# A change to a kernel

A Trainium2 kernel in Tile. Each change is traced through the code before it is run; then its result is given, and at the end why.

## The inputs

From the reference program:

~~~python
kernel_name = 'mk_conv_preact_d2_conv_nhwc192_2ff76a'
~~~

The reference program's inputs, by name, type and shape:

~~~text
x: float32 [4, 64, 64, 192]
L0_conv_in_proj_weight: float32 [768, 192]
L0_conv_out_proj_weight: float32 [192, 384]
L0_conv_x_proj_weight: float32 [4, 44, 384]
L0_conv_dt_projs_weight: float32 [4, 384, 12]
L0_conv_dt_projs_bias: float32 [4, 384]
L0_conv_A_logs: float32 [1536, 16]
L0_conv_Ds: float32 [1536]
L0_conv_out_norm_weight: float32 [384]
L0_conv_out_norm_bias: float32 [384]
L1_conv_W_in: float32 [192, 768]
L1_conv_conv_w: float32 [384, 1, 3, 3]
L1_conv_conv_b: float32 [384]
L1_conv_W_x: float32 [384, 44]
L1_conv_W_dt: float32 [12, 384]
L1_conv_b_dt: float32 [384]
L1_conv_A_log: float32 [384, 16]
L1_conv_D_param: float32 [384]
L1_conv_W_out: float32 [384, 192]
L1_conv_gamma: float32 [384]
L1_conv_beta: float32 [384]
~~~

## The kernel

This version passes the check below. Parts that the changes do not touch are left out, as marked.

~~~python
import math
from contextlib import ExitStack
import numpy as np
import concourse.bass as bass
import concourse.tile as tile
from concourse import mybir
from concourse._compat import with_exitstack
F32 = mybir.dt.float32
AF = mybir.ActivationFunctionType
ALU = mybir.AluOpType
NB, HW, CH = 4, 64, 192
L = HW * HW
DI, NS, DR, KD = 384, 16, 12, 4
ND = DI // 128
CB, NC2 = 96, 2
LC = 512
NCH = L // LC
NG = 2
NXD = DR + 2 * NS
NX = 64
NJ = LC // 128
SEG = 128
# ... lines 23 to 25 left out
RW = 30
PART = 4
NR = -(-L // RW)
HALF = 64
ND2 = 2 * DI
W = NB * DI
SHIFT = 2.5
REACH = 118.0
# ... lines 34 to 38 left out
class Layer:
    def __init__(self, tc, ctx, consts, second, w, scratch, alive=None):
# ... lines 41 to 43 left out
        self.ident, self.group, self.onesm, self.one = consts
        self.xg_dram, self.bc_pool = scratch
        self.n_xp = 1 if second else KD
        wp = ctx.enter_context(tc.tile_pool(name=f"w{second:d}", bufs=1))
# ... lines 48 to 52 left out
        self.w_dt = load("w_dt", [DR, self.n_xp, DI])
# ... lines 54 to 78 left out
    def run(self, src, dst):
        tc = self.tc
        with tc.tile_pool(name="u", bufs=1) as pu:
            self.u = pu.tile([128, ND, L], F32, name="u")
            self.project(src)
            with tc.tile_pool(name="y", bufs=1) as py:
# ... lines 85 to 173 left out
    def scans(self):
        nc, tc, second = self.tc.nc, self.tc, self.second
        with ExitStack() as ctx:
# ... lines 177 to 199 left out
            def prepare(k, c, first):
# ... lines 201 to 212 left out
                w = pv.tile([128, ND, LC], F32, name="cum", bufs=2 if second else 1)
                for d in range(ND):
# ... lines 215 to 218 left out
                    bias = self.b_dt[:, ws, d : d + 1]
# ... lines 220 to 230 left out
                if second:
                    cum = w
# ... lines 233 to 242 left out
                    if short:
                        end = pv.tile([128, ND, 1], F32, name="end")
                        nc.vector.tensor_mul(end, last(cum, k), self.A_max.unsqueeze(2))
                        top = pv.tile([128, 1], F32, name="top")
# ... lines 247 to 257 left out
            for at, (k, c, first) in enumerate(items):
                ws = 0 if second else k
                dt, dtu, cum, rows = ready
                yp = [ps_y.tile([128, LC], F32, name="yp") for _ in range(ND)]
                for g in range(NS // NG):
# ... lines 263 to 274 left out
                    if second:
                        for i in range(NG):
                            n = g * NG + i
                            for d in range(ND):
                                nc.scalar.activation(
# ... lines 280 to 282 left out
                                    bias=self.ln_q,
                                    scale=self.A[:, ws, d, n : n + 1],
# ... lines 285 to 322 left out
    def finish(self, src, dst):
        nc, tc = self.tc.nc, self.tc
        with ExitStack() as ctx:
# ... lines 326 to 332 left out
            for t in range(NCH):
# ... lines 334 to 338 left out
                yt = self.y[:, :, t * LC : (t + 1) * LC]
# ... lines 340 to 371 left out
class Stage:
    def norm(self, src, pl, ps, pt):
# ... lines 374 to 376 left out
        for t in range(NCH):
            xl = pl.tile([128, LC // 128, CH], F32, name="xl")
            nc.sync.dma_start(xl, src[t * LC : (t + 1) * LC, :].rearrange("(j p) c -> p j c", p=128))
            for i in range(NC2):
# ... lines 381 to 383 left out
                nc.scalar.copy(xT[:, i, t * LC : (t + 1) * LC], tp)
# ... lines 385 to 399 left out
        nc.scalar.activation(rs, rs, AF.Sqrt, bias=self.gn_eps[:CB])
# ... lines 401 to 413 left out
        nc.vector.tensor_scalar_mul(self.bias, bp, -1.0)
# ... lines 415 to 424 left out
    def load_y(self, y, t, py, pl, pos):
        yt = py.tile([128, NJ, DI], F32, name="yt")
        self.tc.nc.sync.dma_start(yt, pos(y, t))
        return yt
# ... lines 429 to 437 left out
    def finish_steps(self, batches, sbuf, banks, pc):
        nc = self.tc.nc
        py, pz, pl, ps, pw = sbuf
# ... lines 441 to 444 left out
        def start(y):
            r = [[self.load_y(y, t, py, pl, pos)] for t in range(NCH)]
            for lo, hi in ((0, 2), (2, NCH)):
# ... lines 448 to 456 left out
                nc.scalar.activation(rs, mv[:, :, 1], AF.Sqrt, bias=self.ln_eps)
                nc.vector.reciprocal(rs, rs)
                off = ps.tile([128, n], F32, name=f"off{lo}")
                nc.vector.scalar_tensor_tensor(off, mv[:, :, 0], -1.0, rs, ALU.mult, ALU.mult)
                for t in range(lo, hi):
                    part = slice((t - lo) * NJ, (t - lo + 1) * NJ)
                    r[t] += [rs[:, part], off[:, part]]
# ... lines 464 to 469 left out
        def gated(zg, yt, rs, off):
            for j in range(NJ):
                part = yt[:, j, :]
                nc.scalar.activation(part, part, AF.Identity, scale=rs[:, j : j + 1], bias=off[:, j : j + 1])
            v = pw.tile([128, ND, LC], F32, name="v")
            for d in range(ND):
                vp = pm.tile([128, LC], F32, name="vp")
                for j in range(NJ):
                    nc.tensor.transpose(
                        vp[:, j * 128 : (j + 1) * 128], yt[:, j, d * 128 : (d + 1) * 128], self.ident
                    )
                nc.scalar.activation(
                    v[:, d, :], vp, AF.Identity, bias=self.beta[:, d : d + 1], scale=self.gamma[:, d : d + 1]
# ... lines 483 to 515 left out
class FirstLayer(Stage):
    def __init__(self, tc, ctx, consts, w, dram, good):
        nc = tc.nc
        self.tc, self.w = tc, w
        self.ident, self.group, self.one = consts
        self.good = good
        self.uT, self.bc, self.xd, self.y_row, self.y_col, self.carry, self.zeros = dram
        wp = ctx.enter_context(tc.tile_pool(name="wf", bufs=1))
# ... lines 524 to 529 left out
        self.w_dt = load("w_dtk", [128, DI])
        self.masks = load("masks", [128, 2, HALF])
        self.hold = load("hold", [128, 2])
        self.late = load("late", [128, NS // 2])
# ... lines 534 to 536 left out
        nc.vector.memset(self.ln_eps, 1e-6)
        self.gn_eps = wp.tile([128, 1], F32, name="gn_eps_f")
        nc.vector.memset(self.gn_eps, GN_EPS)
        self.shift = {}
        for by in (1.0, -1.0, -NS):
            self.shift[by] = wp.tile([128, 1], F32, name=f"shift_{len(self.shift)}")
            nc.vector.memset(self.shift[by], by * SHIFT)
# ... lines 544 to 550 stand in the diff
        nc.vector.tensor_scalar_mul(self.tri, self.tri, a_col)
        self.dsum = wp.tile([128, DI], F32, name="dsum_f")
        with tc.tile_pool(name="d4", bufs=1) as pd:
            d4 = pd.tile([128, KD, DI], F32, name="d4")
            nc.sync.dma_start(d4, w["D_rows"].partition_broadcast(128))
            nc.vector.tensor_add(self.dsum, d4[:, 0, :], d4[:, 1, :])
            nc.vector.tensor_add(self.dsum, self.dsum, d4[:, 2, :])
# ... lines 558 to 568 left out
            nc.vector.tensor_scalar(a_log, a_log, 1e-12, None, ALU.is_le)
            top = pd.tile([128, 1], F32, name="a_top")
            nc.vector.tensor_reduce(top, a_log.rearrange("p k d n -> p (k d n)"), mybir.AxisListType.X, ALU.min)
            nc.vector.tensor_tensor(self.good, self.good, top, ALU.min)
            z = pd.tile([128, W], F32, name="z")
            nc.vector.memset(z, 0.0)
            nc.sync.dma_start(self.zeros, z[:RW])
            near = L // 2 // RW * RW
            nc.sync.dma_start(self.y_col[near : L - near], z[: L - 2 * near].rearrange("p (b e) -> p b e", b=NB))
            for t in self.carry:
                nc.sync.dma_start(t, z[:, : 4 * W // 64])
# ... lines 580 to 584 left out
    def load_y(self, y, t, py, pl, pos):
        nc = self.tc.nc
        yt = py.tile([128, NJ, DI], F32, name="yt")
        nc.sync.dma_start(yt, pos(y[0], t))
# ... lines 589 to 593 left out
        nc.gpsimd.tensor_tensor(yt, yt, yc, ALU.add)
        return yt
    def inspect(self, var, ps):
        nc = self.tc.nc
        n = var.shape[1]
        ok = ps.tile([128, n], F32, name=f"ok{n}")
        nc.vector.tensor_scalar(ok, var, 3.0e38, None, ALU.is_le)
        low = ps.tile([128, 1], F32, name="low")
        nc.vector.tensor_reduce(low, ok, mybir.AxisListType.X, ALU.min)
        nc.vector.tensor_tensor(self.good, self.good, low, ALU.min)
    def reach(self):
# ... lines 605 to 612 stand in the diff
        with ExitStack() as ctx:
            pool = lambda name, bufs, **k: ctx.enter_context(tc.tile_pool(name=name, bufs=bufs, **k))
            px, pl, ps, p2, p1 = pool("xT", 2), pool("ld", 3), pool("st", 2), pool("pp2", 2), pool("pp1", 1)
            pm = pool("pm", 3, space=bass.MemoryType.PSUM)
            pt = pool("pt", 2, space=bass.MemoryType.PSUM)
            pq = pool("pq", 2, space=bass.MemoryType.PSUM)
            pb = pool("pb", 1, space=bass.MemoryType.PSUM)
            rows = LC // HW
            def normed(src):
                self.xT = px.tile([CB, NC2, L], F32, name="xT")
                self.w_in = ps.tile([CB, NC2, 2 * DI], F32, name="w_in")
                self.bias = ps.tile([128, 2 * ND], F32, name="bias")
                self.norm(src, pl, ps, pt)
                return self.xT, self.w_in, self.bias
            ready = normed(srcs[0])
            for b, gate in enumerate(gates):
                xT, w_in, bias = ready
                xw = p1.tile([128, L], F32, name="xw")
# ... lines 631 to 633 left out
                for t in range(NCH):
                    if t == NCH // 2 and b + 1 < NB:
                        ready = normed(srcs[b + 1])
                    at = slice(t * LC, (t + 1) * LC)
                    spread = lambda a: a[at].rearrange("(j p) e -> p j e", p=128)
                    u = p2.tile([128, ND, LC], F32, name="u")
                    for e in range(ND):
                        nc.scalar.activation(u[:, e, :], in_proj(e, t), AF.Identity, bias=bias[:, e : e + 1])
                    ut = p2.tile([128, NJ, DI], F32, name="ut")
                    du = p2.tile([128, NJ, DI], F32, name="du")
                    for j in range(NJ):
                        part = slice(j * 128, (j + 1) * 128)
                        q = pq.tile([128, DI], F32, name="q")
                        for e in range(ND):
                            nc.tensor.transpose(q[:, e * 128 : (e + 1) * 128], u[:, e, part], self.ident)
                        nc.scalar.copy(ut[:, j, :], q)
                        nc.vector.tensor_mul(du[:, j, :], q, self.dsum)
                    nc.sync.dma_start(spread(self.uT[:, b, :]), ut)
                    nc.sync.dma_start(spread(self.y_row[:, b, :]), du)
# ... lines 653 to 657 left out
                    bt = p2.tile([64, LC], F32, name="bt")
# ... lines 659 to 664 left out
                    xh = p2.tile([32, LC], F32, name="xh")
# ... lines 666 to 668 left out
                    zg = p2.tile([128, ND, LC], F32, name="zg")
                    for e in range(ND):
                        nc.scalar.activation(zg[:, e, :], in_proj(ND + e, t), AF.Identity, bias=bias[:, ND + e : ND + e + 1])
# ... lines 672 to 674 left out
    def scans(self):
        nc, tc = self.tc.nc, self.tc
        with ExitStack() as ctx:
            pool = lambda name, bufs, **k: ctx.enter_context(tc.tile_pool(name=name, bufs=bufs, **k))
            p1, p2, p3 = pool("b1", 1), pool("b2", 2), pool("b3", 3)
            p_x, p_b = pool("bx", 7), pool("bb", 3)
            ps_a = pool("psa", 1, space=bass.MemoryType.PSUM)
            ps_f = pool("psf", 1, space=bass.MemoryType.PSUM)
            ps_p = pool("psp", 1, space=bass.MemoryType.PSUM)
            ps_o = pool("pso", 1, space=bass.MemoryType.PSUM)
            ident, minus, masks, tri = self.ident, self.minus, self.masks, self.tri
            N = NR * NS
            SMALL = 4 * W // 64
            sets = lambda t: t.rearrange("p (b e) -> p b e", b=NB)
            cols = lambda i: slice(i * DI, (i + 1) * DI)
            wide = lambda i: slice(i * LC, (i + 1) * LC)
            half = lambda i: slice(i * HALF, (i + 1) * HALF)
            top = lambda k: k // 2 * HALF + k % 2 * RW
# ... lines 693 to 698 stand in the diff
            ut = p1.tile([128, W], F32, name="ut")
            yold = p1.tile([128, W], F32, name="yold")
            nc.vector.memset(ut, 0.0)
            nc.vector.memset(yold, 0.0)
            at_b = [p1.tile([2 * NB, NS, 128], F32, name=f"at_b{i}") for i in range(2)]
            for t in at_b:
                nc.sync.dma_start(t, self.w["at_b"])
            at_c = [p1.tile([2 * NB, NS, HALF], F32, name=f"at_c{i}") for i in range(2)]
            for t in at_c:
                nc.vector.memset(t, 1.0)
            own = p1.tile([2 * NB, NB], F32, name="own")
            nc.sync.dma_start(own, self.w["own"])
# ... lines 711 to 721 left out
                    yield row, lo, m
                    row, lo, n = row + m, lo + m, n - m
            def place(dram, k, lo, n):
                if k % 2 == 0:
                    return dram[lo : lo + n]
                return dram.rearrange("(h w) b e -> w h b e", w=HW)[lo // HW, lo % HW : lo % HW + n]
            class Round:
                def __init__(self, r):
                    self.r = r
                def load_xd(self):
                    for i, k in enumerate((0, 2, 1, 3)):
                        row, lo, n = block(k, self.r)
                        at = k // 2 * HALF + k % 2 * (DR + 1)
                        of = xd_dram[i * DR : (i + 1) * DR, :, lo : lo + n]
                        row += k % 2 * RW
                        nc.sync.dma_start(xd[at : at + DR, :, row : row + n], of)
                def load_u(self):
                    for k in range(KD):
                        for row, lo, n in runs(k, self.r, RW, k % 2 == 1):
                            row += top(k)
                            nc.sync.dma_start(sets(ut)[row : row + n], place(uT, k, lo, n))
                def load_bc(self):
                    for i, k in enumerate((0, 2, 1, 3)):
                        row, lo, n = block(k, self.r)
                        at = i * 2 * NS
                        a, to = k // 2, k % 2 * RW + row
                        b = slice(a * NB, (a + 1) * NB)
# ... lines 749 to 759 stand in the diff
                    for n, (w, t) in enumerate(terms):
                        for a in range(2):
                            for b in range(2):
                                nc.tensor.matmul(
                                    self.m[half(b), a, :DI],
                                    w(a, 2 * b + j),
                                    t(a, 2 * b + j),
                                    start=start and n == 0,
                                    stop=stop and n == len(terms) - 1,
                                    skip_group_check=True,
                                )
                def v(self, j):
                    mine = lambda a: slice(a * HALF, a * HALF + 2 * (DR + 1))
                    self.swap(j, [(lambda a, b: xd[mine(a), b, :], lambda a, b: w_dt[mine(a), :])])
                def parts(self, j):
                    if j == 0:
                        self.e = p1.tile([128, W], F32, name="e")
                        self.up = p1.tile([128, W], F32, name="up")
                    nc.scalar.activation(paired(self.e, j), self.m[:, :, :DI], AF.Abs)
                    nc.scalar.activation(paired(self.up, j), self.m[:, :, :DI], AF.Relu)
                def exp(self):
                    nc.scalar.activation(self.e, self.e, AF.Exp, scale=-1.0)
                def log(self):
                    self.l = p1.tile([128, W], F32, name="l", tag="l")
                    nc.scalar.activation(self.l, self.e, AF.Ln, bias=one)
                def plus(self):
                    self.d = p1.tile([128, W], F32, name="d")
# ... lines 787 to 796 stand in the diff
                    nc.vector.tensor_mul(paired(self.dtu, j), self.m[:, :, :DI], paired(ut, j))
                def keep_dt(self, j):
# ... lines 799 to 836 stand in the diff
                        row, lo, n = block(k, r)
                        for c in range(2):
                            at = c * HALF + k % 2 * RW
                            to = yold[at : at + RW, k // 2 * ND2 : (k // 2 + 1) * ND2]
                            if k > 1 and r == MIDDLE:
                                nc.sync.dma_start(to, zeros[:, :ND2])
                            elif k % 2 == 0 or r >= MIDDLE:
                                nc.sync.dma_start(
# ... lines 845 to 861 stand in the diff
                        for c in range(2):
                            at = c * HALF + k % 2 * RW + row
                            of = self.y[at : at + n, k // 2 * ND2 : (k // 2 + 1) * ND2]
                            of = of.rearrange("p (j e) -> p j e", j=2)
                            to = (y_row, y_col)[k % 2][lo : lo + n, 2 * c : 2 * c + 2]
                            if k > 1 and self.r == MIDDLE:
                                nc.gpsimd.dma_start(to, of, accum_op=ALU.add)
                            else:
# ... lines 870 to 892 stand in the diff
            AHEAD = 6
            LEAD = 33
            rounds = [Round(r) for r in range(NR)]
            plan = {}
            for it in rounds:
                for at, engine, f in it.steps():
# ... lines 899 to 902 left out
            xs, bs, outs, sxs, small, back = {}, {}, {}, {}, {}, {}
            of = lambda s: rounds[s // NS]
            def narrow(to, t, c):
                nc.sync.dma_start(to[half(c)], end(t, c))
            def carry_in(s):
                n = state(s)
                v = carry[(n - 1) // 2].rearrange("(c p q r k) f -> p r q c (k f)", c=2, p=2, q=2, r=2)
                for r in range(2):
                    to = xs[s][r * HALF + 2 * RW : r * HALF + 2 * RW + 2].rearrange("q (c f) -> q c f", c=2)
                    nc.sync.dma_start(to, v[n % 2, r])
            def keep_end(s, j):
                if j == 0:
                    sxs[s] = p3.tile([128, W], F32, name="sx")
                nc.scalar.copy(paired(sxs[s], j), accs[j][:, :, :DI])
            def shrink(s):
                small[s] = p3.tile([128, SMALL], F32, name="small")
                for c in range(2):
                    narrow(small[s], sxs[s], c)
# ... lines 921 to 927 stand in the diff
                nc.sync.dma_start(carry[(state(s) - 1) // 2], back[s])
            def outer(s):
                outs[s] = ps_o.tile([128, LC], F32, name="o")
                cs, p = of(s).cs, of(s).r % 2
                for h in range(2):
                    n = state(s) - 1 - h
                    at = slice(h * NB * HALF, (h + 1) * NB * HALF)
                    nc.tensor.matmul(
                        outs[s][:, at], at_b[p][:, n, :], cs[:, n % PART].rearrange("q b l -> q (b l)"),
                        start=True, stop=True, skip_group_check=True,
                    )
            def cut_b(s):
                bs[s] = p_b.tile([128, 2, NB, HALF], F32, name="b")
                o = outs[s].rearrange("p (h b l) -> p h b l", h=2, b=NB)
                nc.vector.tensor_tensor(bs[s], o, bc(masks, 2, NB), ALU.mult)
            def grown(s, engine):
                it = of(s)
                if s not in xs:
                    xs[s] = p_x.tile([128, W], F32, name="x")
                if s % NS == 0:
                    if engine is nc.gpsimd:
                        for i in (1, 2, 0):
                            engine.tensor_tensor(xs[s][:, wide(i)], it.dtu[:, wide(i)], it.g[:, wide(i)], ALU.mult)
                    return
                part = slice(0, LC) if engine is nc.vector else slice(LC, W)
                f = it.f0 if engine is nc.vector else it.f
                engine.tensor_tensor(xs[s][:, part], xs[s - 1][:, part], f, ALU.mult)
            def mix(s, j):
                for r in range(2):
                    for c in range(2):
                        b = 2 * c + j
                        nc.tensor.matmul(
                            accs[j][half(c), r, :DI], bs[s - s % 2][half(r), s % 2, b, :], xs[s][half(r), cols(b)],
# ... lines 961 to 969 stand in the diff
                for s in range(-LEAD, N + 6):
                    on = lambda q: 0 <= q < N
                    pair = lambda q: on(q) and state(q) % 2 == 1
                    if pair(s - 1):
                        shrink(s - 1)
                    if pair(s - 5):
                        carry_out(s - 5)
                    if on(s + AHEAD - 2):
                        carry_in(s + AHEAD - 2)
                    planned(s, "sp")
# ... lines 980 to 985 left out
                    if on(s + AHEAD):
# ... lines 987 to 990 left out
                    if on(s):
                        for j in range(2):
                            weigh(s, j)
                    if on(s + AHEAD):
                        grown(s + AHEAD, nc.vector)
                    if on(s + 2) and s % 2 == 0:
                        cut_b(s + 2)
# ... lines 998 to 1011 stand in the diff
        if dram is not None:
            shapes = {"dt": [128, ND, LC], "cum": [128, ND, LC], "dtuT": [128, NJ, DI], "bT": [128, NJ, NS]}
            shapes["rows"] = [NS, LC]
            self.dram = {n: dram.tile(shape, F32, name=f"{n}_{name}") for n, shape in shapes.items()}
    def shapes(self):
        nb = self.width // 128
        return {"dt": [128, ND, self.width], "cum": [128, ND, self.width], "dtuT": [128, nb, DI], "bT": [128, nb, NS]}
    def pieces(self, name, t):
        if self.whole is None:
            return [(t, self.dram[name])]
        of, n, r = self.whole.dram[name], self.width // KD, []
        if name in ("dt", "cum"):
            to = t.rearrange("p d (h k w) -> p d h k w", h=2, w=n)
            of = of.rearrange("p d (h k w) -> p d h k w", h=2, w=SEG)
            for d in range(ND):
                for h in range(2):
                    r.append((to[:, d, h], of[:, d, h, :, h * (SEG - n) : h * (SEG - n) + n]))
            return r
        for k in range(KD):
            block, at = divmod(k * n, 128)
            lo = 0 if k < 2 else SEG - n
            r.append((t[at : at + n, block, :], of[lo : lo + n, k, :]))
        return r
    def c_pieces(self, lo, hi, t):
# ... lines 1036 to 1038 left out
        to = t.rearrange("p (h n k w) -> p h n k w", h=2, n=hi - lo, k=2)
        of = self.whole.dram["rows"][lo:hi, :].rearrange("n (h k w) -> h k n w", h=2, w=SEG)
        at = lambda h: slice(h * (SEG - n), h * (SEG - n) + n)
        return [(to[:, h, :, k, :], of[h, k][:, at(h)]) for h in range(2) for k in range(2)]
def halves(t):
    return t.rearrange("... (h w) -> ... h w", h=2)
def scan_add(nc, to, a, b, first, backward):
    along = (lambda v: v[:, ::-1]) if backward else (lambda v: v)
    nc.vector.tensor_tensor_scan(along(to), along(a), along(b), first, ALU.mult, ALU.add)
class SecondLayer(Stage):
    CLASSES = ((0, 1, 2 * SEG), (1, 4, SEG), (4, 8, SEG // 2), (8, 16, SEG // 4))
    def __init__(self, tc, ctx, consts, w, dram, alive):
        nc = tc.nc
        self.tc, self.w, self.alive, self.dram = tc, w, alive, dram
        self.ident, self.group, self.one = consts
        wp = ctx.enter_context(tc.tile_pool(name="ws", bufs=1))
# ... lines 1055 to 1059 left out
        self.w_dt = load("w_dtb", [DR + 1, 1, DI])
# ... lines 1061 to 1065 left out
        nc.scalar.activation(self.A, self.A, AF.Exp)
# ... lines 1067 to 1070 left out
        for i, (lo, hi, _) in enumerate(self.CLASSES):
            nc.vector.tensor_reduce(self.A_max[:, i], self.A[:, 0, :, lo:hi], mybir.AxisListType.X, ALU.max)
# ... lines 1073 to 1083 left out
        for at in (0, SEG, 3 * SEG - 1, 4 * SEG - 1):
# ... lines 1085 to 1087 left out
        nc.vector.tensor_scalar_mul(self.d4, d[:, 0, :], float(KD))
# ... lines 1089 to 1098 left out
    def project(self, batches):
        nc, tc = self.tc.nc, self.tc
        with ExitStack() as ctx:
# ... lines 1102 to 1108 left out
            half = NCH // 2
            def normed(src):
                self.xT = px.tile([CB, NC2, L], F32, name="xT")
                self.w_in = ps.tile([CB, NC2, 2 * DI], F32, name="w_in")
                self.bias = ps.tile([128, 2 * ND], F32, name="bias")
                self.norm(src, pl, ps, pt)
                return self.xT, self.w_in, self.bias
            ready = normed(batches[0][0])
            for b, (_, y, gate, uc_dram) in enumerate(batches):
                xT, w_in, bias = ready
# ... lines 1119 to 1122 left out
                for e in range(ND):
# ... lines 1124 to 1128 left out
                    for t in range(NCH):
                        nc.scalar.activation(
                            pad[:, 1 + t * rows : 1 + (t + 1) * rows, 1 : 1 + HW],
                            in_proj(e, t).rearrange("p (h w) -> p h w", w=HW),
                            AF.Identity,
                            bias=bias[:, e : e + 1],
                        )
                    for q in range(2):
                        nh = half * rows
                        acc = pa.tile([128, nh, HW], F32, name="acc")
                        part = lambda tap: pad[:, q * nh + tap // 3 : q * nh + tap // 3 + nh, tap % 3 : tap % 3 + HW]
                        weight = lambda tap: self.cw[:, e, tap : tap + 1]
                        u = pu.tile([128, nh, HW], F32, name="u")
                        nc.scalar.activation(acc, part(0), AF.Identity, scale=weight(0))
                        for tap in range(1, 9):
                            nc.vector.scalar_tensor_tensor(acc, part(tap), weight(tap), acc, ALU.mult, ALU.add)
                        nc.scalar.activation(u, acc, AF.Silu, bias=self.cb[:, e : e + 1])
                        wide = u.rearrange("p h w -> p w h")
                        n = SEG // HW
                        for r in range(2):
                            k, row = (0, r * n) if q == 0 else (2, nh - (r + 1) * n)
                            to = uc[:, r, e, k * SEG : (k + 1) * SEG].rearrange("p (h w) -> p h w", w=HW)
                            nc.scalar.copy(to, u[:, row : row + n, :])
                            for k, col in ((1, r * n), (3, HW - (r + 1) * n)):
                                to = uc[:, r, e, k * SEG : (k + 1) * SEG].rearrange("p (w h) -> p w h", h=HW)
                                nc.scalar.copy(to[:, :, q * nh : (q + 1) * nh], wide[:, col : col + n, :])
                        nc.scalar.activation(acc, u, AF.Identity, scale=self.d4[:, e : e + 1])
                        flat = acc.rearrange("p h w -> p (h w)")
                        for t in range(half):
                            dq = pq.tile([128, NJ, 128], F32, name="dq")
                            for j in range(NJ):
                                at = t * LC + j * 128
                                nc.tensor.transpose(dq[:, j, :], flat[:, at : at + 128], self.ident)
                            du = pl.tile([128, NJ, 128], F32, name="du")
                            nc.scalar.copy(du, dq)
                            at = (q * half + t) * LC
# ... lines 1165 to 1174 left out
    def prepare(self, ucs, batches):
        nc, tc = self.tc.nc, self.tc
        with ExitStack() as ctx:
            pool = lambda name, bufs, **k: ctx.enter_context(tc.tile_pool(name=name, bufs=bufs, **k))
            p2, p3 = pool("q2", 2), pool("q3", 3)
# ... lines 1180 to 1182 left out
            ident = self.ident
# ... lines 1184 to 1211 left out
            def sums(dt, before):
                cum = p3.tile([128, ND, LC], F32, name="cum")
                for d in range(ND):
                    for k in range(KD) if before is not None else range(2):
                        w = SEG if before is not None else LC // 2
                        part = slice(k * w, (k + 1) * w)
                        if before is None:
                            scan_add(nc, cum[:, d, part], self.keep[:, part], dt[:, d, part], 0.0, k == 1)
                        else:
                            one = self.one.to_broadcast([128, SEG])
                            scan_add(nc, cum[:, d, part], one, dt[:, d, part], ends(before, d, k), k >= 2)
                return cum
            def test(cum, r):
                for i, (_, _, n) in enumerate(self.CLASSES):
# ... lines 1226 to 1232 left out
                    top = p2.tile([128, 1], F32, name="top")
# ... lines 1234 to 1267 left out
    def scans(self, batches, ys):
        nc, tc = self.tc.nc, self.tc
        with ExitStack() as ctx:
            pool = lambda name, bufs, **k: ctx.enter_context(tc.tile_pool(name=name, bufs=bufs, **k))
            p1, p2, p3, p4, p5 = (pool(f"s{b}", b) for b in (1, 2, 3, 4, 5))
# ... lines 1273 to 1275 left out
            ident = self.ident
            LAG = 2
            HALF = LC // 2
# ... lines 1279 to 1283 left out
            N, PER = len(flat), len(flat) // len(batches)
# ... lines 1285 to 1290 left out
            sg, xTs, xs, as_, hs, cs, ends = {}, {}, {}, {}, {}, {}, {}
            each = lambda states: [(i, n, HALF // len(states)) for i, n in enumerate(states)]
            def by_state(g, of, to, func, scale=1.0, bias=0.0):
# ... lines 1294 to 1306 left out
                A = self.A if scale == 1.0 else self.A_half
                for i, n in enumerate(states):
                    for d in range(ND):
                        nc.scalar.activation(
# ... lines 1311 to 1313 left out
                            scale=A[:, 0, d, n : n + 1],
                            bias=bias,
# ... lines 1316 to 1322 left out
            def blocks(g):
# ... lines 1324 to 1327 left out
                of = lambda b: (b, states[0]) if it.width == LC else (b // 2, states[b % 2])
# ... lines 1329 to 1334 left out
            def c_rows(g):
                it, states, _ = flat[g]
                cs[g] = p3.tile([128, LC], F32, name="bct")
# ... lines 1338 to 1397 left out
            def end_y(b):
                y = p1.tile([128, NJ, DI], F32, name="ytm")
                for i in range(ND):
                    to = y.rearrange("p j e -> p (j e)")[:, i * LC : (i + 1) * LC]
                    (nc.scalar.copy if i == 1 else nc.vector.tensor_copy)(to, yp[i])
                stores.extend(store(y, b, 0))
# ... lines 1404 to 1465 left out
def two_layer_vmamba(ctx: ExitStack, tc, x, out, ident, group, w0, w1):
    nc = tc.nc
    cp = ctx.enter_context(tc.tile_pool(name="const", bufs=1))
    dr = ctx.enter_context(tc.tile_pool(name="dram", bufs=1, space=bass.MemoryType.DRAM))
    bc_pool = ctx.enter_context(tc.tile_pool(name="rows", bufs=4, space=bass.MemoryType.DRAM))
    ident_t = cp.tile([128, 128], F32, name="ident")
# ... lines 1472 to 1476 left out
    one = cp.tile([128, 1], F32, name="one")
# ... lines 1478 to 1492 left out
            dr.tile([RW, W], F32, name="zeros"),
# ... lines 1494 to 1503 left out
        top = cp.tile([1, 2], F32, name="top_all")
# ... lines 1505 to 1560 left out
    at = {0: 0, 2: DR, 1: 32, 3: 32 + DR}
# ... lines 1562 to 1566 left out
    one = np.zeros((NX, 1), np.float32)
    one[DR] = 1
    rows = lambda k: k // 2 * HALF + k % 2 * (DR + 1)
    cols = lambda k: k // 2 * HALF + k % 2 * RW
# ... lines 1571 to 1576 left out
        own, last = slice(cols(k), cols(k) + RW), k // 2 * HALF + 2 * RW + k % 2
        tri = np.tri(RW, dtype=np.float32)
# ... lines 1579 to 1582 left out
    masks, hold = np.zeros((128, 2, HALF), np.float32), np.ones((128, 2), np.float32)
    for k in range(KD):
        last = k // 2 * HALF + 2 * RW + k % 2
        own = slice(cols(k), cols(k) + RW)
# ... lines 1587 to 1590 left out
        hold[last] = hold[last + 2] = [1, 0]
        at_b[k // 2 * NB : (k // 2 + 1) * NB, :, last] = 1
    pairs = np.arange(NS // 2)
    late = [np.broadcast_to(-SHIFT * (2 * pairs + 2 - q), (32, NS // 2)) for q in range(2)]
# ... lines 1595 to 1629 left out
~~~

## The check

Each version is built for the chip and then run in the instruction-level simulator with its race detector on. The run must end, and the outputs must be finite and agree with the reference within bounds. A version can fail by a data race, a semaphore race, a deadlock, NaN or inf, wrong values, a read of memory that it has not written, or a refusal by the build. The simulator fills memory that was never written with NaN and refuses most reads of bytes that still belong to an earlier tile. Tile gives a tile its slot at its first write; tiles of one tag take their slots in the order in which the code first writes them, while other ready work may be reordered; a deadlock over slots is found when the kernel is built.

## Change 1, to the kernel above

~~~diff
--- before.py
+++ after.py
@@ -544,7 +544,6 @@
         self.minus = wp.tile([128, 128], F32, name="minus_f")
         nc.vector.tensor_scalar_mul(self.minus, self.ident, -1.0)
         self.far = wp.tile([128, 4 * W // 64], F32, name="far_f")
-        nc.vector.memset(self.far, -3.0e38)
         a_col = load("a_col", [128, 1])
         nc.scalar.activation(a_col, a_col, AF.Exp)
         self.tri = load("steps", [128, 128])
@@ -605,8 +604,8 @@
         nc = self.tc.nc
         with self.tc.tile_pool(name="reach", bufs=1) as pool:
             top = pool.tile([128, 1], F32, name="tot_top")
-            nc.vector.tensor_reduce(top, self.far, mybir.AxisListType.X, ALU.max)
-            nc.vector.tensor_scalar(top, top, REACH / NS - SHIFT, None, ALU.is_le)
+            nc.vector.tensor_reduce(top, self.far, mybir.AxisListType.X, ALU.min)
+            nc.vector.tensor_scalar(top, top, SHIFT - REACH / NS, None, ALU.is_ge)
             nc.vector.tensor_tensor(self.good, self.good, top, ALU.min)
     def project(self, srcs, gates):
         nc, tc = self.tc.nc, self.tc
@@ -693,6 +692,8 @@
             end = lambda t, c: t[c * HALF + 2 * RW : (c + 1) * HALF]
             state = lambda s: NS - s % NS
             accs = [ps_a.tile([128, 2, LC], F32, name=f"acc{j}") for j in range(2)]
+            far = accs[1][:, 1, DI : DI + SMALL]
+            nc.vector.memset(far, 3.0e38)
             paired = lambda t, j: t.rearrange("p (r j e) -> p r j e", r=2, j=2)[:, :, j, :]
             xd = p1.tile([128, NB, HALF], F32, name="xd")
             nc.sync.dma_start(xd, self.w["grid"])
@@ -749,11 +750,11 @@
                         of = lambda at: bc_dram[at : at + NS, :, lo : lo + n].rearrange("n b l -> b n l")
                         nc.sync.dma_start(at_b[self.r % 2][b, :, a * HALF + to : a * HALF + to + n], of(at))
                         nc.sync.dma_start(at_c[self.r % 2][b, :, to : to + n], of(at + NS))
-                def spread(self, part):
-                    self.cs = p2.tile([2 * NB, PART, NB, HALF], F32, name="cs")
+                def spread(self, part, b):
+                    if b == 0:
+                        self.cs = p2.tile([2 * NB, PART, NB, HALF], F32, name="cs")
                     at = NS - (part + 1) * PART
-                    for b in range(NB):
-                        nc.scalar.mul(self.cs[:, :, b, :], at_c[self.r % 2][:, at : at + PART, :], own[:, b : b + 1])
+                    nc.scalar.mul(self.cs[:, :, b, :], at_c[self.r % 2][:, at : at + PART, :], own[:, b : b + 1])
                 def swap(self, j, terms, start=True, stop=True):
                     if start:
                         self.m = ps_p.tile([128, 2, LC], F32, name="p")
@@ -787,10 +788,11 @@
                     nc.gpsimd.tensor_scalar(self.d, self.e, 1.0, 1.0, ALU.add, ALU.mult)
                     nc.gpsimd.tensor_scalar(self.d, self.d, -1.0, 1.0, ALU.add, ALU.mult)
                 def delta(self, j, at):
-                    terms = [(ident, self.e), (minus, self.d)] if at == 0 else [(ident, self.l), (ident, self.up)]
-                    part = lambda t: (lambda a, b: t[half(a), cols(b)])
-                    of = [(lambda a, b, w=w: w[half(a), half(a)], part(t)) for w, t in terms]
-                    self.swap(j, of, start=at == 0, stop=at == 1)
+                    w, t = minus if at == 2 else ident, getattr(self, ("up", "e", "d", "l")[at])
+                    self.swap(
+                        j, [(lambda a, b: w[half(a), half(a)], lambda a, b: t[half(a), cols(b)])],
+                        start=at == 0, stop=at == 3,
+                    )
                 def times_u(self, j):
                     if j == 0:
                         self.dtu = p1.tile([128, W], F32, name="dtu")
@@ -799,38 +801,41 @@
                     if j == 0:
                         self.dt = p1.tile([128, W], F32, name="dt")
                     nc.scalar.copy(paired(self.dt, j), self.m[:, :, :DI])
-                def sums(self, i):
+                def sums_far(self):
+                    self.m = ps_p.tile([128, 2, LC], F32, name="p")
+                    for i in range(2):
+                        nc.tensor.matmul(self.m[:, i, :], tri, self.dt[:, wide(i + 1)], start=True, stop=True)
+                def first_far(self):
+                    self.g = p1.tile([128, W], F32, name="g", tag="l")
+                    m = self.m.rearrange("p i e -> p (i e)")
+                    nc.scalar.activation(self.g[:, LC:], m, AF.Exp, bias=shift[-NS], scale=float(NS))
+                def fall_far(self):
+                    self.f = p2.tile([128, W - LC], F32, name="f")
+                    m = self.m.rearrange("p i e -> p (i e)")
+                    nc.scalar.activation(self.f, m, AF.Exp, bias=shift[1.0], scale=-1.0)
+                def sums_near(self):
                     self.cums = ps_o.tile([128, LC], F32, name="o")
-                    nc.tensor.matmul(self.cums, tri, self.dt[:, wide(i)], start=True, stop=True)
-                def fall(self, i):
-                    if i == 0:
-                        self.f0 = ps_f.tile([128, LC], F32, name="f0")
-                        to = self.f0
-                    else:
-                        if i == 1:
-                            self.f = p2.tile([128, W - LC], F32, name="f")
-                        to = self.f[:, wide(i - 1)]
-                    nc.scalar.activation(to, self.cums, AF.Exp, bias=shift[1.0], scale=-1.0)
-                def first(self, i):
-                    if i == 1:
-                        self.g = p1.tile([128, W], F32, name="g", tag="l")
-                    nc.scalar.activation(self.g[:, wide(i)], self.cums, AF.Exp, bias=shift[-NS], scale=float(NS))
+                    nc.tensor.matmul(self.cums, tri, self.dt[:, wide(0)], start=True, stop=True)
+                def first_near(self):
+                    nc.scalar.activation(self.g[:, wide(0)], self.cums, AF.Exp, bias=shift[-NS], scale=float(NS))
+                def fall_near(self):
+                    self.f0 = ps_f.tile([128, LC], F32, name="f0")
+                    nc.scalar.activation(self.f0, self.cums, AF.Exp, bias=shift[1.0], scale=-1.0)
                 def sums_d(self, j):
                     dt = self.dt
                     self.swap(j, [(lambda a, b: tri[half(a), half(a)], lambda a, b: dt[half(a), cols(b)])])
                 def keep_sums(self, j):
                     if j == 0:
                         self.fd = p2.tile([128, W], F32, name="fd")
-                        self.cum = p1.tile([128, W], F32, name="cum", tag="yt")
-                    m = self.m[:, :, :DI]
-                    nc.scalar.activation(paired(self.fd, j), m, AF.Exp, bias=shift[1.0], scale=-1.0)
-                    nc.scalar.activation(paired(self.cum, j), m, AF.Identity, bias=shift[-1.0])
+                    nc.scalar.activation(paired(self.fd, j), self.m[:, :, :DI], AF.Exp, bias=shift[1.0], scale=-1.0)
                 def keep_total(self):
                     self.tot = p2.tile([128, SMALL], F32, name="tot")
                     for c in range(2):
-                        narrow(self.tot, self.cum, c)
+                        narrow(self.tot, self.fd, c)
+                def log_total(self):
+                    nc.scalar.activation(self.tot, self.tot, AF.Ln)
                 def test(self):
-                    nc.vector.tensor_tensor(far, far, self.tot, ALU.max)
+                    nc.vector.tensor_tensor(far, far, self.tot, ALU.min)
                 def load_y(self):
                     r = self.r
                     for k in range(KD):
@@ -845,17 +850,13 @@
                                     to[row : row + n].rearrange("p (j e) -> p j e", j=2),
                                     (y_row, y_col)[k % 2][lo : lo + n, 2 * c : 2 * c + 2],
                                 )
-                def add_old(self, j):
-                    for r in range(2):
-                        for c in range(2):
-                            nc.tensor.matmul(
-                                accs[j][half(c), r, :DI], ident[half(c), half(c)], yold[half(c), cols(2 * r + j)],
-                                start=False, stop=True, skip_group_check=True,
-                            )
                 def end_y(self, j):
                     if j == 0:
-                        self.y = p1.tile([128, W], F32, name="yt", tag="yt")
-                    nc.scalar.copy(paired(self.y, j), accs[j][:, :, :DI])
+                        self.y = p1.tile([128, W], F32, name="yt")
+                    fd = paired(self.fd, j)
+                    nc.vector.tensor_tensor(paired(self.y, j), accs[j][:, :, :DI], fd, ALU.mult)
+                def add_old(self):
+                    nc.gpsimd.tensor_tensor(self.y, self.y, yold, ALU.add)
                 def store_y(self):
                     for k in range(KD):
                         row, lo, n = block(k, self.r)
@@ -870,23 +871,22 @@
                                 nc.sync.dma_start(to, of)
                 def steps(self):
                     s = lambda f, *a: (lambda: f(*a))
-                    r = [(-30, "sp", self.load_xd), (-20, "sp", self.load_u), (-11, "sp", self.load_bc)]
-                    r += [(PART * i - 4, "act", s(self.spread, i)) for i in range(NS // PART)]
+                    r = [(-32, "sp", self.load_xd), (-20, "sp", self.load_u), (-11, "sp", self.load_bc)]
+                    for i in range(NS // PART):
+                        r += [(PART * i - 7 + b, "act", s(self.spread, i, b)) for b in range(NB)]
                     for j in range(2):
-                        r += [(2 * j - 23, "pe", s(self.v, j)), (2 * j - 22, "act", s(self.parts, j))]
-                        for i in range(2):
-                            r += [(3 * j + i - 18, "pe", s(self.delta, j, i))]
-                        r += [(3 * j - 16, "dve", s(self.times_u, j)), (3 * j - 16, "act", s(self.keep_dt, j))]
-                        r += [(2 * j - 11, "pe", s(self.sums_d, j)), (2 * j - 10, "act", s(self.keep_sums, j))]
-                    r += [(-19, "act", self.exp), (-18, "act", self.log), (-19, "pool", self.plus)]
-                    for i, at in ((1, -12), (2, -10), (0, -8)):
-                        r += [(at, "pe", s(self.sums, i)), (at + 1, "act", s(self.first, i))]
-                        r += [(at + 1, "act" if i else "late", s(self.fall, i))]
-                    r += [(-4, "sp", self.keep_total), (-1, "dve", self.test)]
-                    r += [(3, "sp", self.load_y), (NS, "sp", self.store_y)]
+                        r += [(2 * j - 25, "pe", s(self.v, j)), (2 * j - 24, "act", s(self.parts, j))]
+                        r += [(4 * j + i - 20, "pe", s(self.delta, j, i)) for i in range(4)]
+                        r += [(4 * j - 16, "dve", s(self.times_u, j)), (4 * j - 16, "act", s(self.keep_dt, j))]
+                        r += [(4 * j - 10, "pe", s(self.sums_d, j)), (4 * j - 9, "act", s(self.keep_sums, j))]
+                    r += [(-20, "act", self.exp), (-18, "act", self.log), (-19, "pool", self.plus)]
+                    r += [(-11, "pe", self.sums_far), (-10, "act", self.first_far), (-10, "act", self.fall_far)]
+                    r += [(-8, "pe", self.sums_near), (-7, "act", self.first_near), (-7, "late", self.fall_near)]
+                    r += [(-4, "sp", self.keep_total), (-2, "act", self.log_total), (-1, "dve", self.test)]
+                    r += [(3, "sp", self.load_y), (NS, "pool", self.add_old), (NS + 1, "sp", self.store_y)]
                     return r
-            w_dt, one, shift, zeros, hold, far, late = (
-                self.w_dt, self.one, self.shift, self.zeros, self.hold, self.far, self.late
+            w_dt, one, shift, zeros, hold, late = (
+                self.w_dt, self.one, self.shift, self.zeros, self.hold, self.late
             )
             uT, bc_dram, xd_dram, y_row, y_col, carry = self.uT, self.bc, self.xd, self.y_row, self.y_col, self.carry
             MIDDLE = L // 2 // RW
@@ -921,7 +921,7 @@
             def decay(s):
                 back[s] = p3.tile([128, SMALL], F32, name="back")
                 n = state(s)
-                nc.scalar.activation(back[s], of(s).tot, AF.Exp, bias=late[:, n // 2 : n // 2 + 1], scale=-float(n))
+                nc.scalar.activation(back[s], of(s).tot, AF.Exp, bias=late[:, n // 2 : n // 2 + 1], scale=float(n))
             def settle(s):
                 nc.gpsimd.tensor_tensor(back[s], back[s], small[s], ALU.mult)
             def carry_out(s):
@@ -961,9 +961,13 @@
                             start=s % NS == 0, stop=state(s) == 1, skip_group_check=True,
                         )
             def weigh(s, j):
-                n = state(s) % 2
+                n = state(s)
+                if n == 1:
+                    of(s).end_y(j)
+                    return
+                hold_n = hold[:, n % 2 : n % 2 + 1]
                 part = accs[j][:, :, :DI]
-                nc.vector.scalar_tensor_tensor(part, part, hold[:, n : n + 1], paired(of(s).fd, j), ALU.mult, ALU.mult)
+                nc.vector.scalar_tensor_tensor(part, part, hold_n, paired(of(s).fd, j), ALU.mult, ALU.mult)
             engines = {e.engine for e in (nc.tensor, nc.scalar, nc.vector, nc.gpsimd, nc.sync)}
             with tc.manual_schedule(engines=engines):
                 tc.keep_in_program_order(nc.scalar.preload_act_table_set("natural_log_exp_and_others"))
@@ -998,14 +1002,12 @@
                     planned(s, "dve")
                     planned(s, "late")
                     for j in range(2):
-                        if on(s) and state(s) == 1:
-                            of(s).add_old(j)
-                            of(s).end_y(j)
                         if on(s + 1):
                             mix(s + 1, j)
                     planned(s, "pe")
                     if on(s + 3) and s % 2 == 1:
                         outer(s + 3)
+            nc.vector.tensor_copy(self.far, far)
 class Chunk:
     def __init__(self, name, width, dram=None, whole=None):
         self.name, self.width, self.whole = name, width, whole
~~~

### Trace

1. The diff in order.
 - `far_f` loses its memset. `reach` becomes a min-reduce with `is_ge`.
 - `far` becomes a slice of `accs[1]` (PSUM, columns 384 to 480 of row r=1), memset to 3.0e38.
 - `spread` handles one `b` per call; tag `cs` (pool `p2`, 2 slots) is allocated at `b == 0`.
 - `delta` has four terms per `j`, into tag `p`.
 - `sums`, `fall` and `first` split into far (tag `p`, then `g`, `f`) and near (tag `o`, then `g`, `f0`).
 - `cum` goes; `tot` is narrowed from `fd`, then `log_total`; `test` uses min.
 - `end_y` multiplies by `fd` on VectorE; `add_old` moves to GpSimd; `steps` is retimed.
 - `decay` flips its scale; `weigh` diverts at state 1; `far` is copied to `self.far` at the end.

2. Does the sign change keep the test? `fd = exp(2.5 - m)`, so after `Ln`, `tot = 2.5 - m`, the negative of the old `m - 2.5`. The bound was 118/16 - 2.5 = 4.875 with max and `is_le`; now it is min with `is_ge` -4.875. `decay` used `-n * tot` and now uses `+n * tot`. These agree.

3. Who writes `self.far` before `reach` reads it? `nc.vector.tensor_copy(self.far, far)` stands after the schedule and inside the pools' `ExitStack`, so the 96 columns are filled while PSUM is live.

4. Can the matmuls destroy `far`? SMALL = 4*1536/64 = 96, and 384+96 = 480 fits the 512-column bank. `mix` writes only `:DI`. Its start flag at `s % NS == 0` covers the bank, but the Trainium skill's PSUM page says the bits are cleared there and not the data. VectorE takes one PSUM input (`far`) and one SBUF input (`tot`), and writes fp32. The bank is shared with PE inside one tile, and Tile serializes two engines on one bank of a tensor. Closed.

5. Tag `p`, one slot, steps modulo 16: v at 7 and 9, read at 8 and 10; delta 0 at 12 to 15, read at 0; delta 1 at 0 to 3, read at 4; `sums_far` at 5, read at 6; `sums_d` at 6 and 10, read at 7 and 11. Four meetings share a step (0, 6, 7, 10). `planned(s, "dve")` stands before `planned(s, "pe")`. The act call is not printed, but everything from the second half of the loop body is, so it lies in lines 980 to 985 or 987 to 990, also before `pe`. Each reader is therefore issued before the next allocation.

6. Tag `o`, one slot: `outer(-6)` is issued at step -9, `cut_b(-6)` at -8, then `sums_near` at -8, `first_near` and `fall_near` at -7, and `outer(-4)` at the end of -7. `f0` is allocated by "late" at -7, after `grown(-1, nc.vector)` in the same step has read the old one. These lines close it.

7. `delta` reads `up` at -20 (written by `parts` at -24 and -22), `e` at -19 (`exp` at -20), `d` at -18 (`plus` at -19), `l` at -17 (`log` at -18). `l` is last read at -13, and `g` takes its slot at -10. `load_xd` at -32 is inside `LEAD = 33`. No missing producer here.

8. `end_y` runs at step 15 through `weigh`, `add_old` at 16, `store_y` at 17, and the next `load_y` at 19. Dropping `hold` touches only rows 60 to 63 of each half, which `store_y` does not store. Last round: N and N+1 are below N+6. `end_y` reads PSUM and SBUF on VectorE and writes SBUF; GpSimd's add has SBUF operands only.

9. `cs`: is the tile bound when `outer` looks it up the one for its states? The lookup is `cs, p = of(s).cs, of(s).r % 2`, made when `outer` is called. The binding is `if b == 0: self.cs = p2.tile(...)`. Spread times are `PART*i - 7 + b`.
 - i=0: steps -7, -6, -5, -4 (states 12 to 15).
 - i=1: steps -3, -2, -1, 0 (states 8 to 11).
 - i=2: steps 1 to 4. i=3: steps 5 to 8.

 `outer(s + 3)` runs at odd s. In round 0:
 - s=-3: `outer(0)`, state 16, n = 15 and 14, `n % PART` = 3 and 2; it needs part 0.
 - s=-1: `outer(2)`, n = 13 and 12; it needs part 0.
 - s=1: `outer(4)`, n = 11 and 10; it needs part 1.

 The earlier timing, `PART*i - 4` with all four `b` in one call, bound part 0 at -4 and part 1 at 0, on either side of `outer(0)` and `outer(2)`, the calls that need part 0.

10. Following it on: at step -3 the act item `spread(1, 0)` rebinds `self.cs` to a second tile and writes only `[:, :, 0, :]`. Then, at the end of the same step, `outer(0)` reads `cs[:, n % PART].rearrange("q b l -> q (b l)")`, all four `b`. The columns for `b` = 1, 2, 3 have no writer yet under this tile; theirs come at -2, -1 and 0. The finished part 0 tile is no longer reachable by the name.

11. Could the unseen line of `planned` shift this? If act items ran one step later, `outer(2)` at step -1 would still look up part 1 with only `b` = 0 and 1 written. If they ran at the printed steps, `b` = 3 is still missing there. The earlier timing leaves no larger shift, since part 1 had to be bound by `outer(4)` at step 1. The fault repeats at every part boundary: `outer(4)` at step 1 meets part 2 bound at 1.

12. What do the bytes hold? In round 0 this is the second `cs` tile of a two-slot tag, so its slot has had no `cs` data. The unwritten three quarters are either NaN fill or bytes of a tile from an earlier pool. Nothing memsets `cs`. The later write cannot be waited for, because it comes after the read in program order. The values would also be of the wrong states, but the unwritten read comes at the same instruction.

13. Weighing: steps 2 to 8 close, the boldest of them being `far` in the accumulator's bank, which the bits-only clear and the `:DI` bound protect. Step 10 is certain on every schedule and occurs in the first round, at the first `outer`. The forecast is a read of memory not written under that tile; wrong states would come behind it.

Verdict before the run: it reads memory that it has not written, or goes out of bounds (chance of passing: 4 in 100).

### Result

The version read memory that it had not written, or went out of bounds.

~~~text
RuntimeError: Attempt to read data for sbuf tensor cs_3358 (id: 319) accessed memory that's potentially conflicting with
  - ut_3085 (line 641, id: 290)
~~~

## Trying a fix

Steps 9, 10 and 12 found this fault: `cs_3358` is the tile looked up before all four `b` are written, and its unwritten bytes still belong to `ut_3085`. The name `self.cs` must stay on the finished part until the last `b`.

~~~diff
--- before.py
+++ after.py
@@ -753,7 +753,9 @@
                 def spread(self, part, b):
                     if b == 0:
-                        self.cs = p2.tile([2 * NB, PART, NB, HALF], F32, name="cs")
+                        self.cs_next = p2.tile([2 * NB, PART, NB, HALF], F32, name="cs")
                     at = NS - (part + 1) * PART
-                    nc.scalar.mul(self.cs[:, :, b, :], at_c[self.r % 2][:, at : at + PART, :], own[:, b : b + 1])
+                    nc.scalar.mul(self.cs_next[:, :, b, :], at_c[self.r % 2][:, at : at + PART, :], own[:, b : b + 1])
+                    if b == NB - 1:
+                        self.cs = self.cs_next
                 def swap(self, j, terms, start=True, stop=True):
                     if start:
~~~

Parts 0 and 1 are now bound at -4 and 0, before `outer(0)` at -3 and `outer(4)` at 1. Two slots suffice: part 2 starts at 1, after part 0's last read at -1, and the next round's part 0 starts at 9, after part 2's last read at 7. No space is added. The remaining risk is a fault hidden so far, chiefly `far` beside the accumulators when a start flag clears the bank's written-bits. Chance of passing: 80 in 100.

The patched version passed the check.

The run confirms that a name moved only at `b == NB - 1` lets the version pass, and that `far` beside the accumulators passes too; it was not run on a chip. The patch cures the fault: each `outer` reads its finished part, with no order added and the split and retiming kept. The forecast's binding steps, such as -4 and 0, rest on the left-out lines of `planned`, which a shift of one step would move.

## Why change 1 failed

`outer` looks its tile up when it is called: `cs, p = of(s).cs, of(s).r % 2`. The code thus decides which tile it reads, and no wait can lead that read to a write that comes later in program order. Before the change one call allocated the tile and filled all four `b`, so the name always stood on a whole part. On a chip the matmuls would take stale bytes and, where written, the wrong states (not run).

The trace in hindsight. Steps 9 and 10 decided it, and both hold: the spreads of part 1 start at -3, and `outer(0)` at the end of -3 needs part 0. The recounted figures hold too: -7 to -4 and -3 to 0 for the spreads, n = 15 and 14 for `outer(0)`, bound 4.875, columns 384 to 480.

Step 5's place for the act call rests on left-out lines; step 11 tested a shift of one step and still found `b` = 2 and 3 missing at `outer(2)`. Step 13 calls step 10 certain on every schedule, at the first `outer`; the place of that first bad read rests on the same left-out lines: under that shift part 0 would be written from -6 to -3 and part 1 bound only at -2, so `outer(0)` at the end of -3 would read a whole part 0 and the first bad read would be at `outer(2)`. Step 12 left open NaN fill or an earlier pool's bytes; the message settles it as an earlier tile's bytes. The patched version keeps `far` in `accs[1]` and the retiming, so its pass does not contradict the closures in steps 2 to 8.

To carry over. When one call that allocates and fills a tile is split over several steps or moved, list for each reader which tile the attribute names at the moment of its call, and which parts of it are written by then.
